# A change to a kernel

A Trainium2 kernel in raw Bass. Each change is traced through the code before it is run; then its result is given, and at the end why.

## The inputs

The reference program's inputs, by name, type and shape:

~~~text
L0_attn_a_x: float32 [8, 256, 128]
L0_attn_a_Wq: float32 [128, 128]
L0_attn_a_bq: float32 [128]
L0_attn_a_Wk: float32 [128, 128]
L0_attn_a_bk: float32 [128]
L0_attn_a_Wv: float32 [128, 128]
L0_attn_a_bv: float32 [128]
L0_attn_a_Wo: float32 [128, 128]
L0_attn_a_bo: float32 [128]
L0_attn_b_Wq: float32 [128, 128]
L0_attn_b_Wk: float32 [128, 128]
L0_attn_b_Wv: float32 [128, 128]
L0_attn_b_Wo: float32 [128, 128]
L0_ffn_ln1_w: float32 [128]
L0_ffn_ln1_b: float32 [128]
L0_ffn_ln2_w: float32 [128]
L0_ffn_ln2_b: float32 [128]
L0_ffn_w_qkv: float32 [128, 384]
L0_ffn_b_qkv: float32 [384]
L0_ffn_w_o: float32 [128, 128]
L0_ffn_b_o: float32 [128]
L0_ffn_w_gate: float32 [128, 8]
L0_ffn_w1: float32 [8, 128, 512]
L0_ffn_b1: float32 [8, 512]
L0_ffn_w2: float32 [8, 512, 128]
L0_ffn_b2: float32 [8, 128]
~~~

## The kernel

This version passes the check below. Parts that the changes do not touch are left out, as marked.

~~~python
import concourse.bass as bass
from concourse import mybir
from contextlib import ExitStack
F32 = mybir.dt.float32
F32R = mybir.dt.float32r
U32 = mybir.dt.uint32
ALU = mybir.AluOpType
ACT = mybir.ActivationFunctionType
AX = mybir.AxisListType
P = 128
D = 128
NB = 8
# ... lines 13 to 22 left out
E = 8
FF = 512
FC = FF // P
# ... lines 26 to 30 left out
LAYERS = ["rope", "ffn", "cov", "ffn"]
EXP_SCALE = {"rope": SCALE, "ffn": SCALE, "cov": 1.0 / HD}
# ... lines 33 to 35 left out
NFOLD = 1
HB = NB // 2
# ... lines 38 to 44 stand in the diff
        self.per = per if isinstance(per, dict) else {k: per for k in LAYERS}
    def after(self, layer, b, k=None):
        per = self.per.get(LAYERS[layer], 0)
        return sum(NB * self.per.get(LAYERS[l], 0) for l in range(layer)) + b * per + (per if k is None else k)
class BlockEvent:
    def __init__(self, sem, per, n=NBLK):
        self.sem = sem
        self.per = per
        self.n = n
    def after(self, ph, j, k=None):
        return (ph * self.n + j) * self.per + (self.per if k is None else k)
def need(eng, event, layer, b, k=None):
    v = event.after(layer, b, k)
    if v > 0:
        eng.wait_ge(event.sem, v)
class Bank:
    def __init__(self):
        self.free = None
    def take(self, eng):
        if self.free is not None:
            need(eng, *self.free)
    def give(self, event, layer, b, k=None):
# ... lines 67 to 78 left out
    def give(self, key, event, layer, b, k=None):
        self.banks[self.place[key]].give(event, layer, b, k)
def build(nc, d, out):
    ctx = ExitStack()
    with ctx:
        def sb(name, shape, dt=F32):
            return ctx.enter_context(nc.sbuf_tensor(name, shape, dt))
# ... lines 86 to 89 left out
        def sem(name):
            return ctx.enter_context(nc.semaphore(name))
# ... lines 92 to 95 left out
        w_o = {k: sb(f"w_o_{k}", [P, D]) for k in ("rope", "ffn", "cov")}
        b_qkv = {k: sb(f"b_qkv_{k}", [P, 3, D]) for k in ("rope", "ffn")}
        b_o = {k: sb(f"b_o_{k}", [P, D]) for k in ("rope", "ffn")}
# ... lines 99 to 101 left out
        w_hi = {k: sb(f"w_hi_{k}", [P, 3 * D], F32R) for k in ("rope", "ffn", "cov")}
        w_lo, w_qkv = {}, {}
# ... lines 104 to 110 stand in the diff
        ident_r = sb("ident_r", [P, 2 * P], F32R)
        iota = sb("iota", [P, E])
# ... lines 113 to 134 left out
        G = sb("G", [P, 2, FC, P])
# ... lines 136 to 162 left out
        rank = sb("rank", [P, GROUPS, E])
        place = sb("place", [P, GROUPS])
        SLOT = sb("SLOT", [P, 2, GROUPS], U32)
        past = sb("past", [P, NTL, E])
        npast = sb("npast", [P, NTL])
        EID = sb("EID", [P, 2, NTL], U32)
        sorted_u = [nc.dram_tensor(f"sorted_u{k}", (NTL * P, D), F32).ap() for k in range(2)]
        sorted_y = [nc.dram_tensor(f"sorted_y{k}", (NTL * P, D), F32).ap() for k in range(2)]
# ... lines 171 to 190 left out
        ready_pool = sem("ready_pool")
        w_rope = sem("w_rope")
# ... lines 193 to 199 stand in the diff
        zero_set = sem("zero_set")
        zeroed = sem("zeroed")
        fold = sem("fold")
        ffn_only = {"ffn": 1}
        ln_stats = event("ln_stats", 4)
        z_ready = event("z_ready", {"rope": 9, "ffn": 15, "cov": 8})
# ... lines 206 to 211 left out
        stacked = event("stacked", {"rope": 9, "ffn": 6, "cov": 10})
        K_READY = {"rope": 3, "ffn": 2, "cov": 4}
        Q_READY = {"rope": 6, "ffn": 4, "cov": 8}
# ... lines 215 to 246 left out
        sorted_ = BlockEvent(sem("sorted"), 13, 2)
        x_turned = BlockEvent(sem("x_turned"), 1, NAT)
        x_copied = BlockEvent(sem("x_copied"), 1, NAT)
        hid = BlockEvent(sem("hid"), 1, NAT)
        hid_act = BlockEvent(sem("hid_act"), FC, NAT)
        expert = BlockEvent(sem("expert"), 1, NAT)
        evacuated = BlockEvent(sem("evacuated"), 1, NAT)
# ... lines 254 to 262 left out
        def act_bank(*key):
            return bankE[:, ring_e.place[key]].rearrange("p k q -> p (k q)")
        def dve_bank(*key):
            return bankR[:, ring_r.place[key]]
        def sequences(ph, s):
            return [(2 * ph + x // NB, x % NB) if 0 <= x < 2 * NB else None for x in range(s - 5, s + 1)]
        STEPS = 2 * NB + 5
# ... lines 270 to 275 stand in the diff
        block = ctx.enter_context(nc.Block())
        @block.sync
        def _(sp):
            xin = d["x"].rearrange("b (t p) d -> p b t d", p=P)
            for b in range(NB):
                sp.dma_start(X[:, b], xin[:, b]).then_inc(in_x[b], 16)
            sp.dma_start(w_gate[:], d["w_gate"]).then_inc(in_ffn, 16)
            sp.dma_start(w_qkv["ffn"][:], d["w_qkv_ffn"]).then_inc(in_ffn, 16)
            sp.dma_start(w_o["ffn"][:], d["w_o_ffn"]).then_inc(in_ffn, 16)
            sp.dma_start(b_qkv["ffn"][:], d["b_qkv_ffn"]).then_inc(in_ffn, 16)
            sp.dma_start(b_o["ffn"][:], d["b_o_ffn"]).then_inc(in_ffn, 16)
            sp.dma_start(lncols[:], d["lncols"]).then_inc(in_ffn, 16)
            sp.dma_start(w_qkv["cov"][:], d["w_qkv_cov"]).then_inc(in_cov, 16)
            sp.dma_start(w_o["cov"][:], d["w_o_cov"]).then_inc(in_cov, 16)
            sp.dma_start(w2[:], d["w2"].rearrange("e (c p) d -> p (e c) d", p=P)).then_inc(in_moe, 16)
            sp.dma_start(b2[:], d["b2"]).then_inc(in_moe, 16)
            sp.dma_start(iota[:], d["iota"]).then_inc(in_moe, 16)
            sp.dma_start(sortc[:], d["sortc"]).then_inc(in_moe, 16)
            sp.wait_ge(zero_set, 1)
            for half in range(2):
                sp.dma_start(sorted_u[half].rearrange("(i p) d -> p i d", p=P),
                             Yg[:, 0:1, :].broadcast_to([P, NTL, D])).then_inc(zeroed, 16)
            def set_shift(layer, b, half):
                need(sp, mT_copied, layer, b, half + 1)
# ... lines 300 to 315 stand in the diff
                k = (ph * NAT + at) % NY
                if ph and i == 0:
                    need(sp, mixed, ph - 1, HB * half + HB - 1)
                need(sp, evacuated, ph, at)
                sp.dma_start(sorted_y[half][i * P:i * P + P, :], Yb[:, k]).then_inc(y_out[k], 16)
            for ph in range(2):
                for s in range(STEPS):
                    u, t, a, m, n, p = sequences(ph, s)
                    if a:
# ... lines 325 to 336 stand in the diff
                sp.dma_start(dst[:, b], X[:, b]).then_inc(out_done, 16)
            sp.wait_ge(out_done, NB * 16)
        @block.tensor
        def _(pe):
            mm = nc.tensor.matmul
# ... lines 342 to 344 left out
            def do_scores(layer, b, i):
                if i % 4 == 0:
                    need(pe, shifted[i // 4], layer, b)
                for h in (2 * i, 2 * i + 1):
                    ring_e.take(pe, ("S", layer, b, h))
                    rows, kb, g = head_rows(layer, b, h)
                    for z in range(TT):
                        k = mm(act_bank("S", layer, b, h)[:, z * T:z * T + T], KT[rows, kb, g, z * P:z * P + P],
# ... lines 353 to 399 left out
            def do_proj(layer, b):
# ... lines 401 to 406 left out
                for t in range(TT):
# ... lines 408 to 411 left out
                    mm(dst, ZT[:, 1, tok], w_hi[kind][:], start=False, stop=True).then_inc(proj.sem, 1)
# ... lines 413 to 438 left out
            def do_onT(layer, b):
                rope = LAYERS[layer] == "rope"
                need(pe, unroped_sum if rope else divided, layer, b)
                ring_e.take(pe, ("onT", layer, b))
                src = O1[:].rearrange("p t h x -> p t (h x)") if rope else On
                for t in range(TT):
                    k = turn(act_bank("onT", layer, b)[:, t * P:t * P + P], src[:, t, :], ident[:])
                k.then_inc(onT.sem, 1)
                ring_e.give(("onT", layer, b), onT_copied, layer, b)
            def do_wo(layer, b):
                need(pe, onT_copied, layer, b)
                ring_r.take(pe, ("wo", layer, b))
                for t in range(TT):
                    k = mm(dve_bank("wo", layer, b)[:, t * D:t * D + D], OnT[:, t * P:t * P + P],
                           w_o[LAYERS[layer]][:], start=True, stop=True)
                k.then_inc(wo.sem, 1)
                ring_r.give(("wo", layer, b), res, layer, b)
            def do_uT(layer, b):
                if LAYERS[layer] == "ffn":
                    need(pe, u_ready, layer, b, 6)
                    ring_e.take(pe, ("uT", layer, b))
                    for t in range(TT):
                        k = turn(act_bank("uT", layer, b)[:, t * P:t * P + P], U[:, b, t, :], ident[:])
                    k.then_inc(uT.sem, 1)
                    ring_e.give(("uT", layer, b), uT_copied, layer, b)
            def do_gate(layer, b):
                if LAYERS[layer] == "ffn":
                    need(pe, uT_copied, layer, b)
                    ring_r.take(pe, ("gate", layer, b))
                    for t in range(TT):
                        k = mm(dve_bank("gate", layer, b)[:, t * E:t * E + E], UT[:, t * P:t * P + P], w_gate[:],
                               start=True, stop=True)
                    k.then_inc(gate.sem, 1)
                    ring_r.give(("gate", layer, b), gate_copied, layer, b)
            def do_fold():
                pe.wait_ge(in_ffn, 6 * 16)
                pe.wait_ge(ready_pool, 6)
                ring_r.take(pe, ("fold",))
# ... lines 477 to 482 stand in the diff
                if n:
# ... lines 484 to 488 left out
                if m:
# ... lines 490 to 497 stand in the diff
                    do_proj(*n)
                if a:
# ... lines 500 to 505 stand in the diff
                    do_scores(*a, 3)
                if m:
                    do_raw(*m, 2)
                if t:
# ... lines 510 to 523 stand in the diff
                    do_scores(*a, 5)
                if m:
# ... lines 526 to 531 stand in the diff
                    do_mT(*m, 0)
                if a:
# ... lines 534 to 541 stand in the diff
                    if LAYERS[n[0]] == "rope":
# ... lines 543 to 551 left out
                if t:
                    do_wo(*t)
                if n and LAYERS[n[0]] == "rope":
# ... lines 555 to 557 left out
            def do_rank(ph, half, part):
                own = OH[:, half * HB * TT:(half + 1) * HB * TT].rearrange("p n k e -> p (n k e)")
                if part == 0:
                    need(pe, gated, ph, 2 * half + 1)
                    ring_r.take(pe, ("totals", ph, half))
                    mm(dve_bank("totals", ph, half)[:, 0:P], own, ones, start=True, stop=True).then_inc(ranked.sem, 1)
                    ring_r.give(("totals", ph, half), sorted_, ph, half, 1)
                else:
                    need(pe, sorted_, ph, half, 1)
                    ring_r.take(pe, ("rank", ph, half))
                    bank = dve_bank("rank", ph, half)
                    mm(bank[:, P:P + E], totals[:], of_expert, start=True, stop=True)
                    mm(bank[:, 0:P], below, own, start=True, stop=False)
                    mm(bank[:, 0:P], totals[:], earlier_groups, start=False, stop=True).then_inc(ranked.sem, 1)
                    ring_r.give(("rank", ph, half), sorted_, ph, half, 7)
            def turn_x(ph, at):
                n = ph * NAT + at
                pe.wait_ge(x_in[n % NX], 16 * (n // NX + 1))
                ring_e.take(pe, ("x", ph, at))
                turn(act_bank("x", ph, at)[:, 0:P], XT[:, n % NX, :], ident[:]).then_inc(x_turned.sem, 1)
                ring_e.give(("x", ph, at), x_copied, ph, at)
# ... lines 579 to 588 stand in the diff
            def outputs(ph, at):
                half, i = divmod(at, NTL)
                if i == 0:
                    need(pe, sorted_, ph, half)
                e = pe.value_load(EID[0:1, half, i:i + 1], min_val=0, max_val=E - 1)
                need(pe, hid_act, ph, at)
                ring_r.take(pe, ("out", ph, at))
                for c in range(FC):
                    k = mm(dve_bank("out", ph, at)[:, 0:D], G[:, (ph * NAT + at) % 2, c, :],
                           w2[:, bass.ds(e * FC + c, 1), :].rearrange("p o d -> p (o d)"),
                           start=(c == 0), stop=(c == FC - 1))
                k.then_inc(expert.sem, 1)
                ring_r.give(("out", ph, at), evacuated, ph, at)
            def do_weT(ph, j):
                need(pe, gated, ph, j)
                ring_e.take(pe, ("weT", ph, j))
                for t in range(BT):
                    k = turn(act_bank("weT", ph, j)[0:E, t * P:t * P + P], WE[:, j * BT + t, :], ident[:])
                k.then_inc(weT.sem, 1)
                ring_e.give(("weT", ph, j), weT_copied, ph, j)
            def do_b2(ph, j):
                need(pe, weT_copied, ph, j)
                ring_r.take(pe, ("b2", ph, j))
                for t in range(BT):
                    k = mm(dve_bank("b2", ph, j)[:, t * D:t * D + D], WT[:, j % 2, t, :], b2[:], start=True, stop=True)
                k.then_inc(b2mix.sem, 1)
# ... lines 615 to 650 stand in the diff
                if i == 8:
# ... lines 652 to 674 left out
            def mixture(ph):
# ... lines 676 to 682 stand in the diff
                for at in range(NAT):
                    if at + 2 < NAT:
                        turn_x(ph, at + 2)
                    if at + 1 < NAT:
# ... lines 687 to 689 left out
                    if ph == 0:
                        fill(layer + 1, at - NTL)
            pe.wait_ge(in_rope, 3 * 16)
            pe.wait_ge(w_rope, 3)
            for ph in range(2):
                for s in own_steps(ph):
                    if ph == 0 and s == 8:
                        pe.wait_ge(in_moe, 4 * 16)
                    if ph == 0 and s == 3:
# ... lines 699 to 706 stand in the diff
            act.dma_start(w_qkv["rope"][:], d["w_qkv_rope"]).then_inc(in_rope, 16)
# ... lines 708 to 715 left out
            def do_exp(layer, b, i):
                for h in (2 * i, 2 * i + 1):
                    need(act, scores, layer, b, h + 1)
                    need(act, pv, layer, b, h // HG - 1)
                    nc.scalar.activation(Pr[:, (h // HG) % 2, h % HG],
                                         act_bank("S", layer, b, h).rearrange("p (k q) -> p k q", k=TT), ACT.Exp,
                                         scale=EXP_SCALE[LAYERS[layer]]).then_inc(exped.sem, 1)
# ... lines 723 to 727 left out
            def do_mT(layer, b, half):
# ... lines 729 to 732 left out
                copy(MT[:, b % 2, half, :], act_bank("mT", layer, b, half)[0:2 * HG, 0:T]).then_inc(mT_copied.sem, 1)
            def do_zT(layer, b):
                need(act, zT, layer, b)
                need(act, proj, layer, b, 0)
                copy(ZT[:].rearrange("p x t -> p (x t)"), act_bank("zT", layer, b)).then_inc(zT_copied.sem, 1)
            def stack_out(dst, bank, t, layer, b):
                return copy(dst[:, kq(layer, b), :, t * P:t * P + P], bank.rearrange("p (g x) -> p g x", g=NG))
            def do_kT(layer, b):
                for t in range(TT):
                    need(act, kT, layer, b, t + 1)
                    stack_out(KT, act_bank("K", layer, b, t), t, layer, b).then_inc(kT_copied.sem, 1)
            def do_qT(layer, b):
                for t in range(TT):
                    need(act, qT, layer, b, t + 1)
                    stack_out(QT, act_bank("Q", layer, b, t), t, layer, b).then_inc(qT_copied.sem, 1)
            def do_onT(layer, b):
                need(act, onT, layer, b)
                need(act, wo, layer, b, 0)
                copy(OnT[:], act_bank("onT", layer, b)[:, 0:T]).then_inc(onT_copied.sem, 1)
            def do_uT(layer, b):
                if LAYERS[layer] == "ffn":
                    need(act, uT, layer, b)
                    need(act, gate, layer, b, 0)
                    if (layer, b) == (1, 0):
                        act.wait_ge(in_ffn, 6 * 16)
# ... lines 758 to 763 stand in the diff
                    do_zT(*n)
                if a:
                    do_exp(*a, 1)
                    do_mT(*a, 1)
                if t:
                    do_pv(*t, 1)
# ... lines 770 to 779 stand in the diff
                if a:
# ... lines 781 to 783 left out
                if a:
                    do_exp(*a, 6)
                if t:
                    do_onT(*t)
                if n:
                    if LAYERS[n[0]] == "rope":
# ... lines 790 to 799 stand in the diff
                need(act, gated, ph, j, GAPS)
                nc.scalar.activation(second[:], gap[:], ACT.Exp).then_inc(gate_exp.sem, 1)
            def do_weT(ph, j):
                need(act, weT, ph, j)
                if ph * NBLK + j >= 2:
                    need(act, b2mix, ph, j - 2)
                copy(WT[:, j % 2], act_bank("weT", ph, j)[0:E, :].rearrange("e (t p) -> e t p", t=BT)).then_inc(
                    weT_copied.sem, 1)
            def copy_x(ph, at):
                need(act, x_turned, ph, at)
                need(act, hid, ph, at - 2)
                nc.scalar.activation(XTT[:, (ph * NAT + at) % 2, :], act_bank("x", ph, at)[:, 0:P], ACT.Identity,
                                     bias=lncols[:, 3:4], scale=lncols[:, 2:3]).then_inc(x_copied.sem, 1)
            def hidden(ph, at):
                n = ph * NAT + at
                need(act, expert, ph, at - 2)
                need(act, hid, ph, at)
# ... lines 817 to 840 stand in the diff
                if i == 11:
# ... lines 842 to 849 left out
                    do_qT(layer, 1)
# ... lines 851 to 856 stand in the diff
                for at in range(NAT):
                    if at + 2 < NAT:
                        copy_x(ph, at + 2)
                    if at + 1 < NAT:
                        hidden(ph, at + 1)
                    drain(ph, at)
                    if ph == 0:
                        fill(layer + 1, at - NTL)
            for ph in range(2):
                for s in own_steps(ph):
                    step(*sequences(ph, s))
                mixture(ph)
        @block.vector
        def _(dve):
# ... lines 871 to 891 left out
            def norm_in(layer, b):
                if layer == 0:
                    dve.wait_ge(in_x[b], 16)
                elif LAYERS[layer] != "ffn":
                    need(dve, mixed, layer // 2 - 1, b)
                else:
                    need(dve, res, layer - 1, b)
                x = layer * NB + b - 2
                if x >= 0:
                    need(dve, z_ready, x // NB, x % NB)
                stats_of(ln_stats, layer, b, X[:, b], stats, meanvar[:, b % 2])
            def norm3_in(layer, b):
                if LAYERS[layer] == "ffn":
                    need(dve, res, layer, b)
                    if b >= 2:
                        need(dve, u_ready, layer, b - 2)
                    stats_of(ln3_stats, layer, b, Hs[:, b], stats3, meanvar3[:, b % 2])
# ... lines 909 to 964 left out
            def residual(layer, b):
                need(dve, wo, layer, b)
                need(dve, z_ready, layer, b)
                dst = Hs if LAYERS[layer] == "ffn" else X
                tt(dst[:, b], dve_bank("wo", layer, b)[:, 0:T].rearrange("p (t d) -> p t d", t=TT), dst[:, b],
                   ALU.add).then_inc(res.sem, 1)
            def do_gate(layer, b):
                if LAYERS[layer] == "ffn":
                    need(dve, gate, layer, b)
                    v.tensor_copy(LG[:, b], dve_bank("gate", layer, b)[:, 0:TT * E].rearrange(
                        "p (t e) -> p t e", t=TT)).then_inc(gate_copied.sem, 1)
            def do_fold():
                dve.wait_ge(fold, 1)
                tt(b_qkv["ffn"][:].rearrange("p c d -> p (c d)"), dve_bank("fold")[:, 0:3 * D],
                   b_qkv["ffn"][:].rearrange("p c d -> p (c d)"), ALU.add).then_inc(folded.sem, 1)
            def centre_w():
# ... lines 981 to 983 left out
                dve.wait_ge(w_cov, 1)
# ... lines 985 to 1002 stand in the diff
                    rotate(*n, 1, 0)
                    rotate(*n, 1, 1)
                if m:
# ... lines 1006 to 1011 stand in the diff
                    do_fold()
                if m:
                    do_max(*m, 3)
                if rope:
                    rotate(*n, 0, 0)
                if m:
# ... lines 1018 to 1040 stand in the diff
            def choose(ph, j):
                if (ph, j) == (0, 0):
                    dve.wait_ge(in_moe, 4 * 16)
                need(dve, gate_copied, 2 * ph + 1, 2 * j + 1)
                if ph * NBLK + j:
                    need(dve, gated, ph, j, 0)
                lg = LG[:, 2 * j:2 * j + 2].rearrange("p b t e -> p (b t) e")
                for t in range(BT):
                    v.max(top[:, t, :], lg[:, t, :]).then_inc(gated.sem, 1)
                for t in range(BT):
                    need(dve, gated, ph, j, t + 1)
                    v.max_index(idx[:, t, :], top[:, t, :], lg[:, t, :]).then_inc(gated.sem, 1)
                tt(gap[:], top[:, :, 1], top[:, :, 0], ALU.subtract).then_inc(gated.sem, 1)
            def weigh(ph, j):
# ... lines 1055 to 1075 left out
                need(dve, gated, ph, j, k + 7)
                tt(we, we, pick[:], ALU.add).then_inc(gated.sem, 1)
# ... lines 1078 to 1116 stand in the diff
                need(dve, b2mix, ph, j)
                need(dve, u_ready, 2 * ph + 1, 2 * j + 1)
                tt(xt[:, j], dve_bank("b2", ph, j).rearrange("p (t d) -> p t d", t=BT), xt[:, j],
                   ALU.add).then_inc(b2_added.sem, 1)
            def evacuate(ph, at):
                n = ph * NAT + at
                need(dve, expert, ph, at)
                if n >= NY:
                    dve.wait_ge(y_out[n % NY], 16 * (n // NY))
                v.tensor_copy(Yb[:, n % NY], dve_bank("out", ph, at)[:, 0:D]).then_inc(evacuated.sem, 1)
            def combine(ph, b):
                need(dve, b2_added, ph, b // 2)
                for t in range(TT):
                    for k in range(2):
                        n = (ph * NB + b) * 2 * TT + 2 * t + k
                        dve.wait_ge(y_in[n % NYG], 16 * (n // NYG + 1))
                        if k:
                            need(dve, mixed, ph, b, 2 * t + 1)
                        v.scalar_tensor_tensor(X[:, b, t, :], Yg[:, n % NYG], SH[:, b * TT + t, k:k + 1], X[:, b, t, :],
                                               ALU.mult, ALU.add).then_inc(mixed.sem, 1)
# ... lines 1137 to 1162 stand in the diff
                    norm_in(layer, 0)
                if i == 6:
                    combine(0, 1)
                if i == 8:
# ... lines 1167 to 1169 left out
                    norm_in(layer, 1)
# ... lines 1171 to 1177 left out
                if i == 15:
                    do_max(layer, 0, 2)
                    combine(0, 2)
                    norm_in(layer, 2)
# ... lines 1182 to 1185 left out
                if i == 20:
                    do_max(layer, 0, 5)
                    combine(0, 3)
                    norm_in(layer, 3)
                if i == 21:
                    do_max(layer, 0, 6)
# ... lines 1192 to 1198 stand in the diff
                    if ph == 0:
                        fill(layer + 1, at - NTL)
                    if ph and at - NTL in (6, 8, 10, 12):
                        combine(ph, (at - NTL) // 2 - 3)
                if ph:
                    for b in range(HB, NB):
                        combine(ph, b)
            for ph in range(2):
                for s in own_steps(ph):
                    if ph == 0 and s == 6:
# ... lines 1209 to 1217 stand in the diff
            g = nc.gpsimd
            g.memset(halves[:], -0.5).then_inc(ready_pool, 1)
# ... lines 1220 to 1237 left out
            def norm(layer, b):
                kind, mv, sm, ev = LAYERS[layer], meanvar[:, b % 2], lnsmall, z_ready
# ... lines 1240 to 1337 left out
            def unrope(layer, b):
                if LAYERS[layer] == "rope":
# ... lines 1340 to 1350 left out
            def close(layer, b):
                if LAYERS[layer] == "ffn":
# ... lines 1353 to 1355 left out
                    if layer == 3:
                        need(pool, uT, 1, b)
                        pool.wait_ge(scattered[b // HB], 16 * GROUPS)
# ... lines 1359 to 1365 stand in the diff
                else:
                    pool.wait_ge(zeroed, 2 * 16)
                for n in range(GROUPS):
                    b, t = divmod(half * HB * TT + n // 2, TT)
# ... lines 1370 to 1372 left out
            def gather(ph, b):
                half = b // HB
                if b % HB == 0:
                    stored = ph * NAT + NTL * half + NTL
                    for k in range(NY):
                        pool.wait_ge(y_out[k], 16 * len(range(k, stored, NY)))
                for x in range(2 * TT):
                    n = (ph * NB + b) * 2 * TT + x
                    if n >= NYG:
                        pool.wait_ge(mixed.sem, n - NYG + 1)
                    at = (b % HB) * 2 * TT + x
                    g.indirect_dma_start(Yg[:, n % NYG], None, sorted_y[half][:, :],
                                         bass.IndirectOffsetOnAxis(ap=SLOT[:, half, at:at + 1], axis=0)).then_inc(
                        y_in[n % NYG], 16)
# ... lines 1387 to 1389 left out
            def split_ffn():
                pool.wait_ge(fold, 1)
                g.tensor_scalar(w_qkv["ffn"][:], w_qkv["ffn"][:], lncols[:, 0:1], 1.0, ALU.mult, ALU.mult).then_inc(w_ffn, 1)
                pool.wait_ge(w_ffn, 1)
                g.tensor_copy(w_hi["ffn"][:], w_qkv["ffn"][:]).then_inc(w_ffn, 1)
                pool.wait_ge(w_ffn, 2)
                g.tensor_tensor(w_lo["ffn"][:], w_qkv["ffn"][:], as32(w_hi["ffn"][:]), ALU.subtract).then_inc(w_ffn, 1)
# ... lines 1397 to 1407 left out
            def step(u, t, a, m, n, p):
# ... lines 1409 to 1426 left out
            for ph in range(2):
                for s in range(STEPS):
# ... lines 1429 to 1434 left out
                        split_cov()
                    if ph and s == 0:
# ... lines 1437 to 1443 stand in the diff
            for b in range(NB):
# ... lines 1445 to 1498 left out
~~~

## The check

Each version is built for the chip and then run in the instruction-level simulator with its race detector on. The run must end, and the outputs must be finite and agree with the reference within bounds. A version can fail by a data race, a semaphore race, a deadlock, NaN or inf, wrong values, a read of memory that it has not written, or a refusal by the build. The simulator fills memory that was never written with NaN and refuses most reads of bytes that still belong to an earlier tile. The race detector takes semaphore waits and drains, with what follows from them, as order. Queue order serves between TensorE's matmuls and transposes, except in the row-tile case below; on another engine it does not order a compute instruction's write after an earlier compute instruction's read, whatever the distance. It also counts as data races, when nothing orders them, two engines on one PSUM bank and 32-partition quadrant, reads included; two matmuls from different row tiles of one tiling mode into one bank and quadrant; and two Pool instructions in which different Q7 cores both read or both write the same 16 partitions, the cores being counted from each operand's start partition. A wait on an engine's compute instruction covers its earlier compute instructions. Most reads of SBUF or PSUM bytes last written under another tensor's name are refused, padding included.

## Change 1, to the kernel above

~~~diff
--- before.py
+++ after.py
@@ -38,7 +38,7 @@
 GROUPS = HB * TT * 2
 NTL = (GROUPS * P + E * (P - 1)) // P
 NAT = 2 * NTL
-NX, NY, NYG = 4, 3, 8
+NX, NW, NY, NYG = 6, 5, 3, 8
 class Event:
     def __init__(self, sem, per):
         self.sem = sem
@@ -104,7 +104,7 @@
         for k in ("rope", "ffn", "cov"):
             w_lo[k], w_qkv[k] = sb2(f"w_lo_{k}", [P, 3 * D])
         wmean = sb("wmean", [P, 2 * H])
-        W1 = sb("W1", [P, NX, FF + FC])
+        W1 = sb("W1", [P, NW, FF + FC])
         w2 = sb("w2", [P, E * FC, D])
         b2 = sb("b2", [E, D])
         ident = sb("ident", [P, P])
@@ -193,7 +193,7 @@
         w_ffn = sem("w_ffn")
         w_cov = sem("w_cov")
         x_in = [sem(f"x_in{k}") for k in range(NX)]
-        w1_in = [sem(f"w1_in{k}") for k in range(NX)]
+        w1_in = [sem(f"w1_in{k}") for k in range(NW)]
         y_out = [sem(f"y_out{k}") for k in range(NY)]
         y_in = [sem(f"y_in{k}") for k in range(NYG)]
         scattered = [sem(f"scattered{k}") for k in range(2)]
@@ -270,6 +270,8 @@
         FILL, DRAIN = 3, 2
         def block_of(u):
             return (u[0] // 2, u[1] // 2) if u and LAYERS[u[0]] == "ffn" and u[1] % 2 else None
+        def timely(u):
+            return None if u and LAYERS[u[0]] == "ffn" and u[1] >= NB - 3 else u
         def own_steps(ph):
             return range(FILL if ph else 0, STEPS - DRAIN)
         ring_e, ring_r = Ring(HG), Ring(3)
@@ -300,16 +302,20 @@
                 for g in range(2):
                     sp.dma_start(QT[SHIFT:P:SL, kq(layer, b), 2 * half + g, :].bitcast(U32),
                                  MT[HG * g:HG * g + HG, b % 2, half, :].bitcast(U32)).then_inc(shifted[half].sem, 16)
-            def load(ph, at):
+            def load_x(ph, at):
                 half, i = divmod(at, NTL)
                 k = (ph * NAT + at) % NX
                 if i == 0:
                     sp.wait_ge(scattered[half], 16 * GROUPS * (ph + 1))
-                    need(sp, sorted_, ph, half)
                 need(sp, x_turned, ph, at - NX)
                 sp.dma_start(XT[:, k], sorted_u[half][i * P:i * P + P, :]).then_inc(x_in[k], 16)
+            def load_w(ph, at):
+                half, i = divmod(at, NTL)
+                k = (ph * NAT + at) % NW
+                if i == 0:
+                    need(sp, sorted_, ph, half)
                 e = sp.value_load(EID[0:1, half, i:i + 1], min_val=0, max_val=E - 1)
-                need(sp, hid_act, ph, at - NX)
+                need(sp, hid_act, ph, at - NW)
                 sp.dma_start(W1[:, k], d["w1b"][bass.ds(e, 1)].rearrange("o p f -> (o p) f")).then_inc(w1_in[k], 16)
             def store(ph, at):
                 half, i = divmod(at, NTL)
@@ -325,12 +331,22 @@
                         set_shift(*a, 1)
                     if m:
                         set_shift(*m, 0)
-                for at in range(NX - 1):
-                    load(ph, at)
-                for at in range(NAT):
-                    if at + NX - 1 < NAT:
-                        load(ph, at + NX - 1)
-                    store(ph, at)
+                def begin(half):
+                    for i in range(NW - 1):
+                        load_w(ph, half * NTL + i)
+                    for i in range(NX - 1):
+                        load_x(ph, half * NTL + i)
+                begin(0)
+                for half in range(2):
+                    for i in range(NTL):
+                        at = half * NTL + i
+                        if i + NX - 1 < NTL:
+                            load_x(ph, at + NX - 1)
+                        if i + NW - 1 < NTL:
+                            load_w(ph, at + NW - 1)
+                        store(ph, at)
+                        if half == 0 and i == NTL - 1 - NY:
+                            begin(1)
             dst = out.rearrange("b (t p) d -> p b t d", p=P)
             for b in range(NB):
                 need(sp, mixed, 1, b)
@@ -477,6 +493,8 @@
                 mm(dve_bank("fold")[:, 0:3 * D], lnb1[:], w_qkv["ffn"][:], start=True, stop=True).then_inc(fold, 1)
                 ring_r.give(("fold",), folded, 0, 0)
             def step(u, t, a, m, n, p):
+                u = timely(u)
+                ranks = m and LAYERS[m[0]] == "ffn" and m[1] == NB - 1
                 if a:
                     do_scores(*a, 0)
                     do_raw(*a, 7)
@@ -490,8 +508,8 @@
                     do_raw(*m, 0)
                 if a:
                     do_mT(*a, 1)
-                if a and LAYERS[a[0]] == "ffn" and a[1] == NB - 1:
-                    do_rank(a[0] // 2, 0, 1)
+                if ranks:
+                    do_rank(m[0] // 2, 0, 0)
                 if t:
                     do_pv(*t, 3, 1)
                 if n:
@@ -500,6 +518,8 @@
                     do_scores(*a, 2)
                 if m:
                     do_raw(*m, 1)
+                if ranks:
+                    do_rank(m[0] // 2, 0, 1)
                 if a:
                     do_pv(*a, 0, 0)
                 if a:
@@ -510,14 +530,14 @@
                     do_outT(*t)
                 if m == (0, 0):
                     do_fold()
+                if u:
+                    do_uT(*u)
                 if a:
                     do_pv(*a, 0, 1)
                 if a:
                     do_scores(*a, 4)
                 if m:
                     do_raw(*m, 3)
-                if u:
-                    do_uT(*u)
                 if a:
                     do_pv(*a, 1, 0)
                 if a:
@@ -526,6 +546,8 @@
                     do_raw(*m, 4)
                 if n and LAYERS[n[0]] != "rope":
                     do_kT(*n)
+                if u:
+                    do_gate(*u)
                 if a:
                     do_pv(*a, 1, 1)
                 if m:
@@ -534,8 +556,6 @@
                     do_scores(*a, 6)
                 if m:
                     do_raw(*m, 5)
-                if u:
-                    do_gate(*u)
                 if t:
                     do_onT(*t)
                 if n:
@@ -579,10 +599,10 @@
             def hidden(ph, at):
                 n = ph * NAT + at
                 need(pe, x_copied, ph, at)
-                pe.wait_ge(w1_in[n % NX], 16 * (n // NX + 1))
+                pe.wait_ge(w1_in[n % NW], 16 * (n // NW + 1))
                 ring_e.take(pe, ("hid", ph, at))
                 for c in range(FC):
-                    k = mm(act_bank("hid", ph, at)[:, c * P:c * P + P], W1[:, n % NX, c * P:c * P + P],
+                    k = mm(act_bank("hid", ph, at)[:, c * P:c * P + P], W1[:, n % NW, c * P:c * P + P],
                            XTT[:, n % 2, :], start=True, stop=True)
                 k.then_inc(hid.sem, 1)
                 ring_e.give(("hid", ph, at), hid_act, ph, at)
@@ -615,36 +635,25 @@
                 ring_r.give(("b2", ph, j), b2_added, ph, j)
             def drain(ph, i):
                 layer = 2 * ph + 1
-                if i == 0:
-                    do_weT(ph, 0)
                 if i == 1:
+                    do_uT(layer, NB - 3)
+                if i == 2:
+                    do_gate(layer, NB - 3)
                     do_uT(layer, NB - 2)
-                    do_onT(layer, NB - 1)
-                if i == 2:
-                    do_b2(ph, 0)
                 if i == 3:
                     do_gate(layer, NB - 2)
-                    do_wo(layer, NB - 1)
                 if i == 4:
-                    do_weT(ph, 1)
+                    do_uT(layer, NB - 1)
                 if i == 5:
-                    do_b2(ph, 1)
-                if i == 6:
-                    do_weT(ph, 2)
-                if i == 7:
-                    do_uT(layer, NB - 1)
+                    do_gate(layer, NB - 1)
                 if i == 8:
-                    do_b2(ph, 2)
+                    do_rank(ph, 1, 0)
                 if i == 9:
-                    do_gate(layer, NB - 1)
-                if i == 12:
-                    do_rank(ph, 1, 0)
-                if i == 13:
                     do_rank(ph, 1, 1)
-                if i == NTL:
-                    do_weT(ph, 3)
-                if i == NTL + 1:
-                    do_b2(ph, 3)
+                if i in (10, 12):
+                    do_weT(ph, i // 2 - 3)
+                if i in (11, 13):
+                    do_b2(ph, i // 2 - 3)
             def fill(layer, i):
                 if i == 7:
                     do_zT(layer, 0)
@@ -676,7 +685,13 @@
                 layer = 2 * ph + 1
                 do_pv(layer, NB - 1, 3, 0)
                 do_pv(layer, NB - 1, 3, 1)
+                do_weT(ph, 0)
                 do_outT(layer, NB - 1)
+                do_weT(ph, 1)
+                do_b2(ph, 0)
+                do_onT(layer, NB - 1)
+                do_b2(ph, 1)
+                do_wo(layer, NB - 1)
                 turn_x(ph, 0)
                 turn_x(ph, 1)
                 hidden(ph, 0)
@@ -699,8 +714,6 @@
                         pe.wait_ge(in_rope2, 4 * 16)
                         pe.wait_ge(ready_pool, 5)
                     step(*sequences(ph, s))
-                    if s == STEPS - DRAIN - 2:
-                        do_rank(ph, 0, 0)
                 mixture(ph)
         @block.scalar
         def _(act):
@@ -758,6 +771,7 @@
                     nc.scalar.activation(UT[:], act_bank("uT", layer, b)[:, 0:T], ACT.Identity, bias=lncols[:, 3:4],
                                          scale=lncols[:, 2:3]).then_inc(uT_copied.sem, 1)
             def step(u, t, a, m, n, p):
+                u = timely(u)
                 if a:
                     do_exp(*a, 0)
                 if n:
@@ -770,10 +784,10 @@
                 if a:
                     do_exp(*a, 2)
                     do_exp(*a, 3)
-                    do_exp(*a, 4)
                 if u:
                     do_uT(*u)
                 if a:
+                    do_exp(*a, 4)
                     do_exp(*a, 5)
                 if n and LAYERS[n[0]] != "rope":
                     do_kT(*n)
@@ -790,10 +804,10 @@
                         do_kT(*n)
                     else:
                         do_qT(*n)
-                if a:
-                    do_exp(*a, 7)
                 if block_of(u) is not None:
                     do_gate_exp(*block_of(u))
+                if a:
+                    do_exp(*a, 7)
                 if n and LAYERS[n[0]] == "rope":
                     do_qT(*n)
             def do_gate_exp(ph, j):
@@ -817,24 +831,21 @@
                 for c in range(FC):
                     nc.scalar.activation(G[:, n % 2, c, :], act_bank("hid", ph, at)[:, c * P:c * P + P],
                                          ACT.Gelu_apprx_tanh,
-                                         bias=W1[:, n % NX, FF + c:FF + c + 1]).then_inc(hid_act.sem, 1)
+                                         bias=W1[:, n % NW, FF + c:FF + c + 1]).then_inc(hid_act.sem, 1)
             def drain(ph, i):
                 layer = 2 * ph + 1
-                if i == 0:
-                    do_weT(ph, 0)
                 if i == 1:
+                    do_uT(layer, NB - 3)
+                if i == 2:
                     do_uT(layer, NB - 2)
-                    do_onT(layer, NB - 1)
+                if i == 3:
+                    do_gate_exp(ph, 2)
                 if i == 4:
-                    do_weT(ph, 1)
+                    do_uT(layer, NB - 1)
                 if i == 6:
-                    do_weT(ph, 2)
-                if i == 7:
-                    do_uT(layer, NB - 1)
-                if i == 10:
                     do_gate_exp(ph, 3)
-                if i == NTL:
-                    do_weT(ph, 3)
+                if i in (10, 12):
+                    do_weT(ph, i // 2 - 3)
             def fill(layer, i):
                 if i == 7:
                     do_zT(layer, 0)
@@ -851,6 +862,9 @@
             def mixture(ph):
                 layer = 2 * ph + 1
                 do_pv(layer, NB - 1, 1)
+                do_weT(ph, 0)
+                do_weT(ph, 1)
+                do_onT(layer, NB - 1)
                 copy_x(ph, 0)
                 copy_x(ph, 1)
                 hidden(ph, 0)
@@ -985,18 +999,24 @@
                 v.tensor_scalar(wmean[:], wmean[:], 1.0 / HD, None, ALU.mult).then_inc(w_cov, 1)
                 dve.wait_ge(w_cov, 2)
                 tt(w, w, wmean[:].unsqueeze(2).broadcast_to([P, 2 * H, HD]), ALU.subtract).then_inc(w_cov, 1)
-            def step(gone, u, t, a, m, n, nxt):
+            def late(p):
+                return p and p[0] == 2 and p[1] >= HB
+            def step(gone, u, t, a, m, n, p, nxt):
+                u = timely(u)
+                ranks = m and LAYERS[m[0]] == "ffn" and m[1] == NB - 1
                 if a:
                     do_max(*a, 7)
-                if a and LAYERS[a[0]] == "ffn" and a[1] == NB - 1:
-                    sort_rows(a[0] // 2, 0)
                 if m:
                     do_max(*m, 0)
+                if ranks:
+                    copy_totals(m[0] // 2, 0)
                 rope = n and LAYERS[n[0]] == "rope"
                 if n:
                     do_proj(*n)
                 if m:
                     do_max(*m, 1)
+                if ranks:
+                    first_rows(m[0] // 2, 0)
                 if n:
                     turn(*n, 0)
                 if rope:
@@ -1006,6 +1026,8 @@
                     do_max(*m, 2)
                 if n:
                     turn(*n, 1)
+                if ranks:
+                    sort_rows(m[0] // 2, 0)
                 if t:
                     divide(*t)
                 if m == (0, 0):
@@ -1018,23 +1040,28 @@
                     do_max(*m, 4)
                 if rope:
                     rotate(*n, 0, 1)
-                if nxt:
-                    if nxt[0] == 2:
-                        combine(0, nxt[1])
+                if ranks:
+                    name_tiles(m[0] // 2, 0)
+                if u:
+                    do_gate(*u)
+                if block_of(u) is not None:
+                    choose(*block_of(u))
+                if late(p):
+                    combine(0, p[1])
+                    norm_in(*p)
+                if nxt and not late(nxt):
                     norm_in(*nxt)
                 if m:
                     do_max(*m, 5)
                 if rope:
                     rotate(*n, 2, 0)
                     rotate(*n, 2, 1)
-                if u:
-                    do_gate(*u)
-                if block_of(gone) is not None:
+                if block_of(gone) == (0, 0) or block_of(gone) == (1, 0):
                     weigh(*block_of(gone))
-                if block_of(u) is not None:
-                    choose(*block_of(u))
                 if m:
                     do_max(*m, 6)
+                if block_of(u) == (0, 1) or block_of(u) == (1, 1):
+                    weigh(*block_of(u))
                 if t:
                     residual(*t)
                     norm3_in(*t)
@@ -1078,39 +1105,40 @@
             def copy_totals(ph, half):
                 need(dve, ranked, ph, half, 1)
                 v.tensor_copy(totals[:], dve_bank("totals", ph, half)[:, 0:P]).then_inc(sorted_.sem, 1)
-            def sort_rows(ph, half):
+            def first_rows(ph, half):
                 bank = dve_bank("rank", ph, half)
-                def done(x):
-                    need(dve, sorted_, ph, half, x)
                 need(dve, ranked, ph, half)
                 if ph:
                     need(dve, mixed, ph - 1, HB * half + HB - 1)
                 v.tensor_scalar(ntiles[:, 0], bank[:, P:P + E], 1.0 / P, (P - 1) / (2.0 * P), ALU.mult,
                                 ALU.add).then_inc(sorted_.sem, 1)
-                done(2)
+                need(dve, sorted_, ph, half, 2)
                 v.tensor_scalar(ntiles[:, 1], ntiles[:, 0], ROUND, ROUND, ALU.add, ALU.subtract).then_inc(sorted_.sem, 1)
-                done(3)
+                need(dve, sorted_, ph, half, 3)
                 tt(upto_n[:], ntiles[:, 1].unsqueeze(1).broadcast_to([P, E, E]), upto, ALU.mult).then_inc(sorted_.sem, 1)
-                done(4)
+                need(dve, sorted_, ph, half, 4)
                 v.tensor_reduce(last[:], upto_n[:], AX.X, ALU.add).then_inc(sorted_.sem, 1)
-                done(5)
+                need(dve, sorted_, ph, half, 5)
                 tt(first[:], last[:], ntiles[:, 1], ALU.subtract).then_inc(sorted_.sem, 1)
-                done(6)
+            def sort_rows(ph, half):
+                bank = dve_bank("rank", ph, half)
+                need(dve, sorted_, ph, half, 6)
                 v.scalar_tensor_tensor(rank[:], first[:].unsqueeze(1).broadcast_to([P, GROUPS, E]), float(P),
                                        bank[:, 0:P].rearrange("p (g e) -> p g e", e=E), ALU.mult,
                                        ALU.add).then_inc(sorted_.sem, 1)
-                done(7)
+                need(dve, sorted_, ph, half, 7)
                 tt(rank[:], rank[:], OH[:, half * HB * TT:(half + 1) * HB * TT].rearrange("p n k e -> p (n k) e"),
                    ALU.mult).then_inc(sorted_.sem, 1)
-                done(8)
+                need(dve, sorted_, ph, half, 8)
                 v.tensor_reduce(place[:], rank[:], AX.X, ALU.add).then_inc(sorted_.sem, 1)
-                done(9)
+                need(dve, sorted_, ph, half, 9)
                 v.tensor_copy(SLOT[:, half], place[:]).then_inc(sorted_.sem, 1)
+            def name_tiles(ph, half):
                 tt(past[:], tile_no.unsqueeze(2).broadcast_to([P, NTL, E]),
                    last[:].unsqueeze(1).broadcast_to([P, NTL, E]), ALU.is_ge).then_inc(sorted_.sem, 1)
-                done(11)
+                need(dve, sorted_, ph, half, 11)
                 v.tensor_reduce(npast[:], past[:], AX.X, ALU.add).then_inc(sorted_.sem, 1)
-                done(12)
+                need(dve, sorted_, ph, half, 12)
                 v.tensor_scalar(EID[:, half], npast[:], float(E - 1), None, ALU.min).then_inc(sorted_.sem, 1)
             xt = X[:].rearrange("p b t d -> p (b t) d").rearrange("p (j t) d -> p j t d", j=NBLK)
             def add_b2(ph, j):
@@ -1137,26 +1165,25 @@
             def drain(ph, i):
                 layer = 2 * ph + 1
                 if i == 2:
-                    add_b2(ph, 0)
+                    do_gate(layer, NB - 3)
+                    choose(ph, 2)
                 if i == 3:
                     do_gate(layer, NB - 2)
-                    residual(layer, NB - 1)
-                    norm3_in(layer, NB - 1)
+                if i == 4:
+                    weigh(ph, 2)
                 if i == 5:
-                    add_b2(ph, 1)
-                if i == 8:
-                    add_b2(ph, 2)
-                if i == 9:
                     do_gate(layer, NB - 1)
                     choose(ph, 3)
-                if i == 11:
+                if i == 7:
                     weigh(ph, 3)
-                if i == 12:
+                if i == 8:
                     copy_totals(ph, 1)
-                if i == 13:
+                if i == 9:
+                    first_rows(ph, 1)
                     sort_rows(ph, 1)
-                if i == NTL + 1:
-                    add_b2(ph, 3)
+                    name_tiles(ph, 1)
+                if i in (11, 13):
+                    add_b2(ph, i // 2 - 3)
             def fill(layer, i):
                 if i == 4:
                     combine(0, 0)
@@ -1192,7 +1219,10 @@
             def mixture(ph):
                 layer = 2 * ph + 1
                 divide(layer, NB - 1)
-                weigh(ph, 2)
+                add_b2(ph, 0)
+                add_b2(ph, 1)
+                residual(layer, NB - 1)
+                norm3_in(layer, NB - 1)
                 for at in range(NAT):
                     evacuate(ph, at)
                     drain(ph, at)
@@ -1209,9 +1239,7 @@
                         centre_w()
                     if ph == 0 and s == 0:
                         norm_in(0, 0)
-                    step(sequences(ph, s - 1)[0], *sequences(ph, s)[:5], sequences(ph, s + 1)[5])
-                    if s == STEPS - DRAIN - 2:
-                        copy_totals(ph, 0)
+                    step(sequences(ph, s - 1)[0], *sequences(ph, s), sequences(ph, s + 1)[5])
                 mixture(ph)
         @block.gpsimd
         def _(pool):
@@ -1359,7 +1387,7 @@
                     normalise(ev, U[:, b], Hs[:, b], lnsmall3)
                     g.tensor_tensor(X[:, b], X[:, b], Hs[:, b], ALU.add).then_inc(ev.sem, 1)
             def scatter(ph, half):
-                need(pool, sorted_, ph, half)
+                need(pool, sorted_, ph, half, 10)
                 need(pool, u_ready, 2 * ph + 1, HB * half + HB - 1, 6)
                 if ph:
                     need(pool, x_turned, ph - 1, NTL * half + NTL - 1)
@@ -1437,7 +1465,7 @@
                         gather(0, 0)
                         gather(0, 1)
                     step(*sequences(ph, s))
-                    if s == STEPS - DRAIN - 1:
+                    if s == STEPS - DRAIN - 2:
                         scatter(ph, 0)
                     if s == STEPS - 1:
                         scatter(ph, 1)
~~~

### Trace

1. Hunks in order.
- `NX, NW, NY, NYG = 6, 5, 3, 8`; W1 and `w1_in` are sized by NW.
- `timely(u)` turns ffn items with b >= 5 into None.
- SP: `load` splits into `load_x` and `load_w`; a new `begin(half)`.
- PE step: both rank parts of half 0 move into the step whose m is (ffn, 7); uT and gate move earlier. `hidden` uses NW. drain and mixture get new places for uT, gate, rank, weT, b2, onT, wo.
- ACT: uT goes before exp 4, the gate exp before exp 7; drain and mixture to match.
- DVE: `late(p)`, the sort cut in three, weigh and choose moved, drain and mixture redone.
- Pool: `scatter` waits for sorted_ count 10 and half 0 follows step 17.

2. Sizes. TT = 2 and HB = 4 give GROUPS = 16. NTL = (2048 + 1016)//128 = 23, NAT = 46, STEPS = 21; own steps end at 18. W1 grows by 516*4 = 2064 bytes a partition. XT, if its left-out allocation uses NX, grows by 1024. The total cannot be formed; growth is small. Three more semaphores are created.

3. Do the W1 slots stay safe? n%5 is used by the load, PE matmul, ACT bias and `w1_in` alike. Tile 5 takes slot 0 after `need(sp, hid_act, ph, at - NW)`, i.e. all four gelus of tile 0; these follow the matmuls and read the bias. In ph 1, tile 46 takes slot 1, last used by tile 41: the event asks (46-5)*4+4 = 168, exactly tiles 0..41. For PE, n = 46 waits 16*(9+1) = 160 on slot 1, whose tiles are 1, 6, ..., 46, ten loads. XT: n = 46, slot 4, tiles 4, 10, ..., 46 are eight, and 46//6+1 = 8. Each slot's semaphore has one DMA in flight, because its reuse follows consumption.

4. Are all tiles loaded once? `begin(0)` gives w 0..3, x 0..4. The loop adds x i+5 while i < 18 (5..22) and w i+4 while i < 19 (4..22). `begin(1)` follows store 19: w 23..26, x 23..27; then the same rule to 45. Nothing is missing or doubled.

5. Can `begin(1)` hang? load_w(26) waits hid_act(21). ACT's gelu 21 needs expert(19), hence ring_r banks freed by evacuations up to 16, hence y_out of store 13, already issued. W 21 and 22 are issued too. load_x(27) waits x_turned(21), done by PE at at = 19. load_x(23) waits scattered[1]: Pool needs sorted_ 10 of half 1, from DVE drain 9, and u_ready of b = 7. PE first wants x 23 at at = 21. Evacuate 22 needs store 19, placed before. The chain runs.

6. EID. load_x dropped the sorted_ wait, but reads no EID. load_w keeps `need(sp, sorted_, ph, half)`, the full 13, and PE's outputs does as well. In ph 1 EID is rewritten only after first_rows waits mixed(0, 3) or (0, 7), downstream of every ph 0 reader.

7. Sorted counts: copy 1; first_rows 2 to 6; sort_rows 7 to 10; name_tiles 11 to 13. SLOT is increment 10, so `need(pool, sorted_, ph, half, 10)` covers it. `last` is read by increment 11, with 5 already waited on. Reuse in the next half: `last` is written after a wait on its own count 4, which covers the older readers; `rank` and `place` likewise. `ntiles` is rewritten first, after `need(dve, ranked, ph, half)`; for half 1 that follows PE's wait on the next half's totals copy. Does this cover the older ntiles read? That read (increment 6) precedes sort_rows's wait on 6, which DVE itself met. Closed.

8. Rank at s = 17, m = (ffn, 7). `need(pe, gated, ph, 1)` wants weigh(1). u = (ffn, 3) is x = 11 at s = 16, where choose and then weigh run; block 0 is chosen at 14 and weighed at 15. Gated order is choose 0, weigh 0, choose 1, weigh 1. n is None at 17. Ring_r order on PE: raw(a,7), raw(m,0), totals, raw(m,1), rank, raw(m,2). DVE consumes in that order; sort_rows frees the rank bank (count 7) after do_max(m,2), needing nothing later from PE. PE's wait for count 1 is met by copy_totals, right after do_max(m,0).

9. Weigh(1) inside step 16 waits for ACT's gate exp. ACT reaches it after exp 6, onT(t) and qT(n). onT needs divide(t), earlier on DVE; choose precedes do_max(m,5). exp 7 now waits behind the gate exp, but gate(u) stands on PE before scores 6, so no loop shows.

10. uT moved: PE scores 3, uT, scores 4 against ACT exp 3, uT, exp 4. Same ring_e order. exp 4 (h = 8) needs pv count 1, from do_pv(a,0,1), which PE issues after uT without waiting on exp 4. UT is overwritten only after the earlier gate.

11. Who handles b = 5, 6, 7? Steps to 18 reach u = 5, skipped by timely. Drain: uT 5 at 1; gate 5, uT 6, choose(2) at 2; gate 6 and gate exp 2 at 3; weigh(2), uT 7 at 4; gate 7, choose(3) at 5; exp at 6; weigh(3) at 7; totals at 8; rank at 9. Each wait finds its producer in the same or an earlier drain. weT and b2: i = 10, 12 give 2, 3 and i = 11, 13 give 2, 3; add_b2 agrees. choose(3) asks gated(ph,3,0), so `top` and `gap` are free.

12. Mixture. PE: weT 0, outT, weT 1, b2 0, onT, b2 1, wo. ACT: weT 0, weT 1, onT. DVE: divide, add_b2 0, 1, residual, norm3. onT needs divided, first on DVE. The X blocks are final by u_ready(1) and (3). norm3_in(7) waits u_ready(5), Pool step 18, after scatter 0 whose SLOT came at DVE step 17.

13. Late items. At s = 3, nxt = (2,4) is skipped; at 4..7 p = (2,4)..(2,7) is combined and then normed. At 7, nxt = (3,0) follows (2,7). Fill did 0..3, so counts stay in order. Could Pool's norm of p block something DVE needs first? Before `late`, DVE needs max(m,4), whose PE raw(m,4) stands before kT(n), so this step's stacking is not needed. Where Pool issues gather(0,4..7) is in left-out lines; gather(0,6) waits for combine(0,4), now half a step or so later. That cannot be settled here.

14. Scatter earlier: u_ready(ffn,3) is closed in Pool step 16; in ph 1 x_turned(0,22) has passed. load_x waits the full 16*16*(ph+1), so DRAM reads follow the writes.

15. Weighing. No printed line gives a race, a lost tile or a wrong count. The riskiest new access is the scatter's SLOT read before the sort ends, closed by the wait for 10 and by `SLOT[:, half]` being increment 10. What remains is a hang through the unseen gather placement or a shortage of space. The forecast is a pass.

Verdict before the run: it passes the check (chance of passing: 80 in 100).

### Result

The version passed the check. It also gave the right result on a Trainium2 chip.

## Why change 1 passed

A near version deadlocked:

~~~text
DeadlockException: Deadlock detected!
simulate(): machine quiescent with 13 timeline(s) still parked — deadlock:
  Core 0: DVE waits for PE, PE waits for DVE.
  Core 0: DVE is stuck at I-18283 (EventSemaphore, just before kernel.py:973): outT (Sem169) is 13 and must be >= 14. PE I-5065 (Matmult, kernel.py:452) would add 1, but comes 3 instructions after I-5062, where PE is stuck; 18 more instructions would add to it.
  Core 0: PE is stuck at I-5062 (Matmult, kernel.py:452): sorted (Sem187) is 6 and must be >= 7. DVE I-18289 (TensorScalarPtr, kernel.py:1126) would add 1, but comes 4 instructions after I-18283, where DVE is stuck; 45 more instructions would add to it.
[cut]
~~~

From that version to this one:

~~~diff
--- before.py
+++ after.py
@@ -1027,8 +1027,8 @@
                 if n:
                     turn(*n, 1)
+                if ranks:
+                    sort_rows(m[0] // 2, 0)
                 if t:
                     divide(*t)
-                if ranks:
-                    sort_rows(m[0] // 2, 0)
                 if m == (0, 0):
                     do_fold()
~~~

The tightest place is DVE's order in the step whose `m` is (ffn, 7). PE issues `do_rank(m[0] // 2, 0, 1)` before `do_outT(*t)`. The rank bank returns only by `ring_r.give(("rank", ph, half), sorted_, ph, half, 7)`, and `ring_r` has three banks. Increment 7 is the first instruction of `sort_rows`, so that call must stand before anything on DVE that waits for outT. This version has `sort_rows(m[0] // 2, 0)` before `divide(*t)`, and after `do_max(*m, 2)`, whose `do_raw(*m, 2)` PE issues before `do_outT(*t)`.

The near version swaps the two. DVE is parked with outT at 13 of 14, likely in divide of (ffn, 5), since 8 + 6 = 14. PE is parked at I-5062 with sorted at 6 of 7. That matmul and I-5065, which would raise outT, are blamed on one source line, so likely a bank take inside `do_outT` reached the rank bank. The body of `do_outT` is left out. I-18289, which would give the seventh increment, comes 4 instructions after the stuck DVE wait. Each engine therefore waits for something queued behind the other's wait. The rule comes from the code's bank hand-over and in-order queues; the message confirms the cycle.

The trace in hindsight. The forecast was right. Step 8 decided it: it found that count 7 frees the rank bank "needing nothing later from PE". It stopped its bank order at raw(m,2), though, and never set `divide(*t)` against `do_outT(*t)`.

Step 11 is false in "Each wait finds its producer in the same or an earlier drain": `do_uT` waits for `u_ready`, which is no drain's increment.

Step 13 is false in "half a step or so later": combine(0,4) moved from s = 3 as `nxt` to the same place at s = 4, one whole step.

The result settles the doubts over gather placement and space. The Pool step numbers in steps 12 and 14 rest on left-out lines.

To carry over. When work that frees a bank of a shared PSUM ring moves within an engine's step, check that the freeing instruction stands before every wait on a producer that needs that bank or comes later in its queue.
